# A change to a kernel

A Trainium2 kernel in raw Bass. Each change is traced through the code before it is run; then its result is given, and at the end why.

## The inputs

From the reference program:

~~~python
kernel_name = 'mk_decoder_preln_d2_seqx_r4_c4dda0'
~~~

The reference program's inputs, by name, type and shape:

~~~text
x: float32 [16, 100, 256]
ctx_1024: float32 [16, 361, 256]
mask_BxS2_ik1: int32 [16, 361]
L0_attn_ln1_g: float32 [256]
L0_attn_ln1_b: float32 [256]
L0_attn_Wq: float32 [256, 1024]
L0_attn_bq: float32 [1024]
L0_attn_Wk: float32 [256, 1024]
L0_attn_bk: float32 [1024]
L0_attn_Wv: float32 [256, 1024]
L0_attn_bv: float32 [1024]
L0_attn_Wg: float32 [256, 1024]
L0_attn_bg: float32 [1024]
L0_attn_decay_logit: float32 [16]
L0_attn_Wo: float32 [1024, 256]
L0_attn_bo: float32 [256]
L0_attn_ln2_g: float32 [256]
L0_attn_ln2_b: float32 [256]
L0_attn_W1: float32 [256, 1024]
L0_attn_b1: float32 [1024]
L0_attn_W2: float32 [1024, 256]
L0_attn_b2: float32 [256]
L0_xattn_Wq: float32 [256, 16, 64]
L0_xattn_bq: float32 [16, 64]
L0_xattn_Wk: float32 [256, 16, 64]
L0_xattn_bk: float32 [16, 64]
L0_xattn_Wv: float32 [256, 16, 64]
L0_xattn_bv: float32 [16, 64]
L0_xattn_Wo: float32 [16, 64, 256]
L0_xattn_bo: float32 [256]
L0_ffn_weight: float32 [256, 256]
L0_ffn_bias: float32 [256]
L0_ffn_delta_w: float32 [256, 8]
L0_ffn_delta_act: float32 [1]
L1_attn_W_attn: float32 [768, 256]
L1_attn_b_attn: float32 [768]
L1_attn_W_proj: float32 [256, 256]
L1_attn_b_proj: float32 [256]
L1_attn_rel_emb: float32 [32, 16]
L1_xattn_Wq: float32 [256, 256]
L1_xattn_Wk: float32 [256, 256]
L1_xattn_Wv: float32 [256, 256]
L1_ffn_w_gate: float32 [768, 256]
L1_ffn_w_up: float32 [768, 256]
L1_ffn_w_down: float32 [256, 768]
~~~

## The kernel

This version passes the check below. Parts that the changes do not touch are left out, as marked.

~~~python
from contextlib import ExitStack, contextmanager
import numpy as np
import concourse.bass as bass
from concourse import mybir
ALU = mybir.AluOpType
ACT = mybir.ActivationFunctionType
F32 = mybir.dt.float32
I32 = mybir.dt.int32
F32R = mybir.dt.float32r
AX_X = mybir.AxisListType.X
AXES_XY = mybir.AxisListType.XY
ds = bass.ds
B, T, D = 16, 100, 256
S = 361
P = 128
KD = D // P
H, DH = 16, 64
C = H * DH
KC = C // P
DH1 = D // H
G = 4
NG = B // G
N = G * T
I1 = 768
KI = I1 // P
BLOCK = 32
KS = [(k * P, min(P, S - k * P)) for k in range((S + P - 1) // P)]
NS = len(KS)
SP = S + S % 2
PI = 16
EPS = 1e-5
ROUND = 12582912.0
EXPONENT = 0x7F800000
BUCKETS, MAX_DISTANCE = 32, 128
LINE = 2 * T - 1
MASKED = -1e30
MASK_FILL = -99999.0
VECTORS = [("L0_attn_ln1_g", 2), ("L0_attn_ln1_b", 2), ("L0_attn_bq", 8), ("L0_attn_bk", 8), ("L0_attn_bv", 8),
# ... lines 39 to 44 left out
NV = _n
def chained(*parts):
    for part in parts:
        yield from part
def vec_col(vec, name, c):
    return vec[:, COL[name] + c:COL[name] + c + 1]
class Chain:
    def __init__(self, engine, sem):
        self.engine, self.sem, self.base, self.n = engine, sem, 0, 0
    def link(self, instruction):
        instruction.then_inc(self.sem, 1)
        self.n += 1
        self.engine.wait_ge(self.sem, self.base + self.n)
    @contextmanager
    def rounds(self, i, count, per, first=0):
        before = self.base + self.n
        self.base, self.n = i * per + (before - first * per), 0
        yield
        assert self.n == per, f"a round links {self.n} ops, not {per}"
        self.base, self.n = before + count * per, 0
def decoder_kernel(nc, a, out):
    with ExitStack() as ctx:
        def sem(name):
            return ctx.enter_context(nc.semaphore(name))
        def sb(name, shape, dt=F32, scope=ctx):
            return scope.enter_context(nc.sbuf_tensor(name, shape, dt))
        bank = [ctx.enter_context(nc.psum_tensor(f"bank{k}", [P, 512], F32)) for k in range(8)]
# ... lines 72 to 210 left out
        scratch = nc.dram_tensor("line_scratch", [H, LINE], F32, kind="Internal").ap()
# ... lines 212 to 229 left out
        ff_q, ff_t, ff_c, ff_mm, ff_x = sem("ff_q"), sem("ff_t"), sem("ff_c"), sem("ff_mm"), sem("ff_x")
        a1_zb, a1_qk, a1_sb, a1_s, a1_sum, a1_max = (sem("a1_zb"), sem("a1_qk"), sem("a1_sb"), sem("a1_s"), sem("a1_sum"),
                                                     sem("a1_max"))
        a1_exp, a1_t, a1_ca, a1_cd, a1_av = sem("a1_exp"), sem("a1_t"), sem("a1_ca"), sem("a1_cd"), sem("a1_av")
        a1_v, a1_vm, a1_rb = sem("a1_v"), sem("a1_vm"), sem("a1_rb")
        a1_y, a1_yt, a1_yc, a1_pr, a1_x, a1_ones = sem("a1_y"), sem("a1_yt"), sem("a1_yc"), sem("a1_pr"), sem("a1_x"), sem("a1_ones")
        xc_in = [sem(f"xc_in{r}") for r in range(G)]
# ... lines 237 to 247 left out
        VEC_DMAS = len(VECTORS) + 1
        BIAS_DMAS = 4 + 8
        RAW_DMAS = 9 + 2
        prep_all = {"transposes": 0}
        def quads():
            jobs = []
            for k in range(KD):
                jobs.append([(raw_attn[:, m, k * P:(k + 1) * P], None) for m in range(4)] + [("qk", k, 0)])
            jobs.append([(raw_attn[:, 4 + m, k * P:(k + 1) * P], None) for k in range(KD) for m in range(2)] + [("v", wv1, 0)])
            jobs.append([(raw_proj[:, m, k * P:(k + 1) * P], None) for k in range(KD) for m in range(2)] + [("v", wproj, 0)])
            jobs.append([(raw_v[:, m, k * P:(k + 1) * P], None) for k in range(KD) for m in range(2)] + [("v", wvx, 0)])
            for need, raw, dst in ((1, raw_up, wup), (2, raw_gate, wgate)):
                for k in range(KD):
                    jobs.append([(raw[:, m, k * P:(k + 1) * P], None) for m in range(4)] + [("cols", dst[:, k, 0:4 * P], need)])
                jobs.append([(raw[:, 4 + m, k * P:(k + 1) * P], None) for k in range(KD) for m in range(2)] + [("tail", dst, need)])
            for i in range(3):
                jobs.append([(raw_down[:, m, (2 * i + j) * P:(2 * i + j + 1) * P], None) for j in range(2) for m in range(2)]
                            + [("down", i, 3)])
            jobs.append([(raw_ffn[:, m, k * P:(k + 1) * P], None) for k in range(KD) for m in range(2)] + [("ffn", wffn, 4)])
            return jobs
        JOBS = quads()
        PAIRS, SETS = B // 2, range(8)
        SB, TB = [0, 1, 2, 3, 4, 7, 0, 1], [4, 7, 2, 3, 4, 7, 2, 3]
        TURN = {1: 3 * NG + 1, 2: 4 * NG + 2, 3: 4 * NG + 3, 4: 4 * NG + 4}
        HEAD = range(H)
        TAIL = {0: H - 3, 1: H - 2, 3: H - 1}
        def item_bank(n):
            return bank[(n + 1) % 3 if n < 8 else n - 5 if n < 10 else (n - 10) % 3]
        def copied(n, odd):
            return n + 1 if n < 10 else 10 + (n - 10) // 2 + (1 if (n - 10) % 2 >= odd else 0)
        COPIED = 13
        def pair(c, e):
            return slice(e * DH, (e + 1) * DH), 2 * c + e
        @block.sync
        def _(sp):
# ... lines 283 to 286 left out
            for name, n in VECTORS:
                r = COL[name]
                if name.startswith("L0_xattn"):
                    sp.dma_start(rows[r:r + n, :], a[name].rearrange("(c h) d -> c (h d)", h=2)).then_inc(vec_in, 16)
                else:
                    sp.dma_start(rows[r:r + n, :], a[name].rearrange("(c p) -> c p", p=P)).then_inc(vec_in, 16)
            sp.dma_start(logits[:], a["L0_attn_decay_logit"].rearrange("(c h) -> c h", h=2)).then_inc(vec_in, 16)
# ... lines 294 to 315 left out
            def load_ctx(b):
                src = a["ctx_1024"][b]
                for k, (k0, n) in enumerate(KS):
                    sp.dma_start(cx[0:n, k, :], src[..., k0:k0 + n, :] if len(src.shape) == 2 else src[:, k0:k0 + n, :]
                                 .rearrange("a s d -> s (a d)")).then_inc(cx_in, 16)
            sp.wait_ge(l0_open, NG + 1)
# ... lines 322 to 332 left out
            def load_1(b, r):
                src, m = a["ctx_1024"][b], a["mask_BxS2_ik1"][b]
                if len(src.shape) == 3:
                    src, m = src.rearrange("a s d -> (a s) d"), m.rearrange("a s -> (a s)")
                for k, (k0, n) in enumerate(KS):
                    sp.dma_start(xc[0:n, r, k, :], src[k0:k0 + n, :]).then_inc(xc_in[r], 16)
                sp.dma_start(mask_i[:, r, :], m.partition_broadcast(T)).then_inc(xc_in[r], 16)
# ... lines 340 to 379 left out
        def _(pe):
# ... lines 381 to 388 left out
            def transposes(banks, count):
                for k in range(KD):
                    for t in range(G):
                        mm = pe.transpose(bank[banks + k][:, t * T:(t + 1) * T], u[:, t, k * P:(k + 1) * P],
                                          ident[0:T, 0:T])
                    mm.then_inc(count, 1)
            def norm_transposes(n):
                with pe.Fori(0, NG) as g:
                    pe.wait_ge(ln_z[n], g + 1)
                    transposes(0, ln_t[n])
                    pe.wait_ge(ln_done[n], KD * g + KD)
            def all_transposes(n):
                for g in range(NG):
                    pe.wait_ge(ln_z[n], g + 1)
                    if g >= 2:
                        pe.wait_ge(ln_done[n], KD * (g - 1))
                    for k in range(KD):
                        for t in range(G):
                            mm = pe.transpose(bank[KD * (g % 2) + k][:, t * T:(t + 1) * T],
                                              z[:, G * g + t, k * P:(k + 1) * P], ident[0:T, 0:T])
                        mm.then_inc(ln_t[n], 1)
                pe.wait_ge(ln_done[n], KD * NG)
# ... lines 411 to 464 left out
            def split_matmul(o, wh, wl, mh, ml, start, stop):
                pe.matmul(o, wh, mh, start=start, stop=False)
                pe.matmul(o, wh, ml, start=False, stop=False)
                return pe.matmul(o, wl, mh, start=False, stop=stop)
            def context(k, o):
                for kt, (k0, r) in enumerate(KS):
                    mm = pe.transpose(o[:, k0:k0 + r], cx[0:r, kt, k * P:(k + 1) * P], ident[0:r, 0:r])
                mm.then_inc(xa_ct, 1)
            def transposed(b, j, first=False):
                pe.wait_ge(xa_p, H * b + j + 1)
                if j >= 2 or not first:
                    pe.wait_ge(xa_pT, H * b + j - 1)
                for kt, (k0, r) in enumerate(KS):
                    mm = pe.transpose(bank[3 + j % 2][0:r, kt * T:(kt + 1) * T], prob[:, j % 4, k0:k0 + r], ident[0:T, 0:T])
                mm.then_inc(xa_t, 1)
            def weighted(b, m, first=False):
                pe.wait_ge(xa_pT, H * b + 2 * m + 2)
                if m >= 2 or not first:
                    pe.wait_ge(xa_o, KC * b + m - 1)
                for kt, (k0, r) in enumerate(KS):
                    mm = pe.matmul(bank[5 + m % 2][:, 0:2 * T], vv[0:r, kt, m * P:(m + 1) * P], pT[0:r, m % 2, kt, :],
                                   start=(kt == 0), stop=(kt == NS - 1))
                mm.then_inc(xa_av, 1)
            def output_product(b, o=bank[7]):
                if b is not None:
                    pe.wait_ge(xa_oT, KC * b + KC)
                for m in range(KC):
                    mm = split_matmul(o[0:T, 0:D], oTh[:, m, :], oTl[:, m, :], wxoh[:, m, :], wxol[:, m, :], m == 0, m == KC - 1)
                mm.then_inc(xa_wo, 1)
            def batch(b, first, last):
                pe.wait_ge(xa_cl, KD * b + KD)
                for n in range(PI):
# ... lines 497 to 500 left out
                    elif n >= 13:
                        pe.wait_ge(*((xa_dve, COPIED * b + copied(n - 3, 1)) if n % 2 == 0
                                     else (xa_act, COPIED * b + copied(n - 3, 0))))
                    elif n < 3 and not first:
                        pe.wait_ge(xa_exp, H * b - 2 + n)
                    o = item_bank(n)
# ... lines 507 to 511 left out
                    elif n < 10:
                        for m in range(4):
                            cols = slice((4 * (n - 8) + m) * P, (4 * (n - 8) + m + 1) * P)
                            for k in range(KD):
                                mm = pe.matmul(o[:, m * T:(m + 1) * T], wxq[:, k, cols], zT[:, k, ds(T * b, T)],
                                               start=(k == 0), stop=(k == KD - 1))
                    else:
                        kt, h = divmod(n - 10, 2)
                        k0, r = KS[kt]
# ... lines 521 to 524 left out
                    mm.then_inc(xa_item, 1)
                    if not first:
                        if n in TAIL:
                            transposed(b - 1, TAIL[n])
# ... lines 529 to 532 left out
                for h in HEAD:
# ... lines 534 to 541 left out
                    split_matmul(bank[h % 3][0:T, 0:SP], qzh[:, h, :], qzl[:, h, :], kTh[:, h // 2, :], kTl[:, h // 2, :],
                                 True, True).then_inc(xa_s, 1)
                    if h >= 3:
                        transposed(b, h - 3, first)
                    if h >= 5 and h % 2:
                        weighted(b, h // 2 - 2, first)
                    if not last and h in (1, 7):
                        k = h // 6
                        if k == 0:
                            pe.wait_ge(cx_in, 16 * NS * b + 32 * NS)
                            pe.wait_ge(xa_x, b + 1)
                        else:
                            pe.wait_ge(xa_cl, KD * b + KD + 1)
                        context(k, bank[7])
            pe.wait_ge(wx_in, 64)
            pe.wait_ge(xa_zero, 5)
            pe.wait_ge(xa_wl, 3)
            pe.wait_ge(xa_wq, 3)
            output_product(None, bank[5])
            pe.wait_ge(cx_in, 16 * NS)
            context(0, bank[6])
            context(1, bank[7])
            pe.wait_ge(xa_x, 1)
            batch(0, True, False)
            with pe.Fori(1, B - 1) as b:
                batch(b, False, False)
            batch(B - 1, False, True)
            for j in TAIL.values():
                transposed(B - 1, j)
            weighted(B - 1, KC - 2)
            weighted(B - 1, KC - 1)
            output_product(B - 1)
            pe.wait_ge(xa_x, B + 1)
            with pe.Fori(0, NG) as g:
                pe.wait_ge(ff_q, g + 1)
                transposes(0, ff_t)
                pe.wait_ge(ff_c, KD * g + KD)
                pe.wait_ge(ff_x, g + 1)
                for t in range(G):
                    for k in range(KD):
                        mm = pe.matmul(bank[4 + t][0:T, 0:D], fqT[:, k, t * T:(t + 1) * T], wffn[:, k, :],
                                       start=(k == 0), stop=(k == KD - 1))
                    mm.then_inc(ff_mm, 1)
            pe.wait_ge(ff_x, NG + 1)
            all_transposes(2)
            pe.wait_ge(relb_in, 112)
            pe.wait_ge(bias_in, 16 * BIAS_DMAS)
            pe.wait_ge(a1_ones, 1)
            for j in range(4):
                mm = pe.matmul(bank[j][0:T, 0:4 * T], mirror[:], relb[:, j].rearrange("q c k -> q (c k)"), start=True, stop=True)
            mm.then_inc(a1_rb, 1)
            pe.wait_ge(a1_sb, 1)
            def queries_keys(i, r):
                w = (wq1, wk1)[r // 2]
                for m in range(2):
                    c = 2 * (r % 2) + m
                    for k in range(KD):
                        mm = pe.matmul(bank[r][:, m * 2 * T:(m + 1) * 2 * T], w[:, k, c * P:(c + 1) * P],
                                       zT[:, k, ds(2 * T * i, 2 * T)], start=(k == 0), stop=(k == KD - 1))
                        if m < 1 or k < KD - 1:
                            yield
                mm.then_inc(a1_qk, 1)
                yield
            def values(i):
                pe.wait_ge(a1_zb, i + 1)
                for p in range(2):
                    for k in range(KD):
                        mm = pe.matmul(bank[5][0:T, p * D:(p + 1) * D], zTb[:, k, p * T:(p + 1) * T], wv1[:, k, :],
                                       start=(k == 0), stop=(k == KD - 1))
                        if p < 1 or k < KD - 1:
                            yield
                mm.then_inc(a1_vm, 1)
                yield
            def weighted_values(p, between, every):
                for j in range(4):
                    for c in range(4):
                        h = 4 * c + j
                        mm = pe.matmul(bank[TB[p]][0:T, h * 17:(h + 1) * 17], p1T[:, p, 4 * j + c, :], v1[:, p, h, :],
                                       start=True, stop=True)
                        if j == 3 and c == 3:
                            mm.then_inc(a1_av, 1)
                        if (4 * j + c) % every == every - 1:
                            next(between, None)
            def outputs(i):
                pe.wait_ge(a1_y, 2 * i + 2)
                for p in range(2):
                    for k in range(KD):
                        mm = pe.transpose(bank[5][:, (2 * p + k) * T:(2 * p + k + 1) * T], y1[:, p, k * P:(k + 1) * P],
                                          ident[0:T, 0:T])
                mm.then_inc(a1_yt, 1)
                pe.wait_ge(a1_yc, i + 1)
                pe.wait_ge(a1_x, 2 * i + 1)
                for p in range(2):
                    for k in range(KD):
                        mm = pe.matmul(bank[6][0:T, p * D:(p + 1) * D], y1T[:, p, k, :], wproj[:, k, :],
                                       start=(k == 0), stop=(k == KD - 1))
                mm.then_inc(a1_pr, 1)
            def two_batches(i, first, last):
                pe.wait_ge(a1_sb, 4 * i + 5)
                for n in SETS:
                    p, j = divmod(n, 4)
                    if n == 4 and not first:
                        pe.wait_ge(a1_y, 2 * i)
                    if n >= 6:
                        pe.wait_ge(a1_sum, 8 * i + n - 5)
                    for c in range(4):
                        mm = pe.matmul(bank[SB[n]][0:T, c * T:(c + 1) * T], q1T[32 * j:32 * j + 32, c, p * T:(p + 1) * T],
                                       k1T[32 * j:32 * j + 32, c, p * T:(p + 1) * T], start=True, stop=True)
                    mm.then_inc(a1_s, 1)
                if not first:
                    pe.wait_ge(a1_v, i + 1)
                    outputs(i - 1)
                for n in SETS:
                    p, j = divmod(n, 4)
                    if n == 4 and not last:
                        for r in range(2):
                            pe.wait_ge(a1_sum, 8 * i + 7 + r)
                            for _ in queries_keys(i + 1, r):
                                pass
                    pe.wait_ge(a1_exp, 8 * i + n + 1)
                    if n < 2:
                        pe.wait_ge(a1_sum, 8 * i + n + 5)
                    if n >= 4:
                        pe.wait_ge((a1_ca, a1_cd)[n % 2], 4 * i + (n - 4) // 2 + 1)
                    for c in range(4):
                        mm = pe.transpose(bank[TB[n]][0:T, c * T:(c + 1) * T], s1[:, p, 4 * j + c, :], ident[0:T, 0:T])
                    mm.then_inc(a1_t, 1)
                pe.wait_ge(a1_ca, 4 * i + 3)
                pe.wait_ge(a1_cd, 4 * i + 2)
                if first:
                    pe.wait_ge(a1_v, i + 1)
                weighted_values(0, iter(()) if last else values(i + 1), 4)
                pe.wait_ge(a1_ca, 4 * i + 4)
                pe.wait_ge(a1_cd, 4 * i + 4)
                weighted_values(1, iter(()) if last else chained(queries_keys(i + 1, 2), queries_keys(i + 1, 3)), 2)
            for r in range(4):
                for _ in queries_keys(0, r):
                    pass
            for _ in values(0):
                pass
            two_batches(0, True, False)
            with pe.Fori(1, PAIRS - 1) as i:
                two_batches(i, False, False)
            two_batches(PAIRS - 1, False, True)
            outputs(PAIRS - 1)
            pe.wait_ge(a1_x, B + 1)
            all_transposes(3)
            with pe.Fori(0, NG) as g:
                for m in range(KD):
                    for k in range(KD):
                        mm = pe.matmul(bank[2 + m][:, 0:N], wqk[:, k, m * P:(m + 1) * P], zT[:, k, ds(N * g, N)],
                                       start=(k == 0), stop=(k == KD - 1))
                    mm.then_inc(x1_q, 1)
                for r in range(G):
                    pe.wait_ge(xc_in[r], 16 * (NS + 1) * g + 16 * (NS + 1))
                    if r >= 1:
                        pe.wait_ge(x1_ca, G * g + r)
                        pe.wait_ge(x1_cd, G * g + r)
                    for k in range(KD):
                        for kt, (k0, n) in enumerate(KS):
                            mm = pe.transpose(bank[k][:, k0:k0 + n], xc[0:n, r, kt, k * P:(k + 1) * P], ident[0:n, 0:n])
                        mm.then_inc(x1_t, 1)
                pe.wait_ge(x1_qc, KD * g + KD)
                for r in range(G):
                    pe.wait_ge(x1_ca, G * g + r + 1)
                    pe.wait_ge(x1_cd, G * g + r + 1)
                    if r >= 2:
                        pe.wait_ge(x1_m, G * g + r - 1)
                    for k in range(KD):
                        mm = pe.matmul(bank[4 + r % 2][0:T, 0:S], qxT[:, k, r * T:(r + 1) * T], xcT[:, r, k, :],
                                       start=(k == 0), stop=(k == KD - 1))
                    mm.then_inc(x1_s, 1)
                for r in range(G):
                    pe.wait_ge(x1_e, G * g + r + 1)
                    if r >= 2:
                        pe.wait_ge(x1_pc, G * g + r - 1)
                    for kt, (k0, n) in enumerate(KS):
                        mm = pe.transpose(bank[6 + r % 2][0:n, kt * T:(kt + 1) * T], sx[:, r, k0:k0 + n], ident[0:T, 0:T])
                    mm.then_inc(x1_pt, 1)
                for r in range(G):
                    pe.wait_ge(x1_pc, G * g + r + 1)
                    if r >= 2:
                        pe.wait_ge(x1_uc, G * g + r - 1)
                    for m in range(KD):
                        for kt, (k0, n) in enumerate(KS):
                            mm = pe.matmul(bank[r % 2][:, m * T:(m + 1) * T], xc[0:n, r, kt, m * P:(m + 1) * P],
                                           pxT[0:n, r, kt, :], start=(kt == 0), stop=(kt == NS - 1))
                    mm.then_inc(x1_u, 1)
                for r in range(G):
                    pe.wait_ge(x1_uc, G * g + r + 1)
                    if r >= 2:
                        pe.wait_ge(x1_x, G * g + r - 1)
                    for m in range(KD):
                        mm = pe.matmul(bank[2 + r % 2][0:T, 0:D], uxT[:, r, m, :], wvx[:, m, :],
                                       start=(m == 0), stop=(m == KD - 1))
                    mm.then_inc(x1_o, 1)
                pe.wait_ge(x1_x, G * g + G)
            def spread(n):
                rows_n = T if n == 0 else P
                pe.wait_ge(f1_am, n + 1)
                pe.transpose(bank[7][0:1, 0:rows_n], amax[0:rows_n, 60:61], ident[0:rows_n, 0:rows_n]).then_inc(f1_amt, 1)
                pe.wait_ge(f1_sc, n + 1)
                pe.matmul(bank[7][:, 256:257], ones[0:1, :], sc[0:1, 30:31], start=True, stop=True).then_inc(f1_scb, 1)
            spread(0)
            norm_transposes(4)
            for n, w in enumerate((wup, wgate)):
                with pe.Fori(0, NG) as g:
                    for m in range(KI):
                        for k in range(KD):
                            mm = pe.matmul(bank[m][:, 0:N], w[:, k, m * P:(m + 1) * P], zT[:, k, ds(N * g, N)],
# ... lines 752 to 767 left out
        def _(act):
            def deviation(turn):
                act.wait_ge(var_ready, turn)
                nc.scalar.activation(std, moments[:, :, 1], ACT.Sqrt, bias=eps[0:T, :]).then_inc(std_ready, 1)
            def column(name, c):
                return vec[:, COL[name] + c:COL[name] + c + 1]
            def norm_copies(n, first_turn, per):
                with act.Fori(0, NG) as g:
                    for r in range(per):
                        deviation(first_turn + per * g + r + 1)
                    for k in range(KD):
                        act.wait_ge(ln_t[n], KD * g + k + 1)
                        dst = zT[:, k, ds(N * g, N)]
                        if n == 0:
                            nc.scalar.activation(dst, bank[k][:, 0:N], ACT.Identity, scale=column("L0_attn_ln1_g", k),
                                                 bias=column("L0_attn_ln1_b", k)).then_inc(ln_done[n], 1)
                        else:
                            nc.scalar.copy(dst, bank[k][:, 0:N]).then_inc(ln_done[n], 1)
            act.wait_ge(vec_in, 16 * VEC_DMAS)
# ... lines 787 to 794 left out
            def all_copies(n, turn):
                act.wait_ge(var_ready, turn)
                nc.scalar.activation(std_all[:], moments_all[:, :, 1], ACT.Sqrt, bias=eps[0:T, :]).then_inc(std_ready, 1)
                for g in range(NG):
                    for k in range(KD):
                        act.wait_ge(ln_t[n], KD * g + k + 1)
                        nc.scalar.copy(zT[:, k, N * g:N * (g + 1)], bank[KD * (g % 2) + k][:, 0:N]).then_inc(ln_done[n], 1)
# ... lines 802 to 857 left out
            def probabilities(b, j, first=False):
                m = j // 2
                if j % 2 == 0 and (m >= 2 or not first):
                    act.wait_ge(xa_av, KC * b + m - 1)
                act.wait_ge(xa_t, H * b + j + 1)
                src = bank[3 + j % 2]
                half = slice((j % 2) * T, (j % 2 + 1) * T)
                nc.scalar.copy(pT[:, m % 2, 0:2, half], src[:, 0:2 * T].rearrange("p (k q) -> p k q", k=2))
                r = KS[2][1]
                nc.scalar.copy(pT[0:r, m % 2, 2, half], src[0:r, 2 * T:3 * T]).then_inc(xa_pT, 1)
            def heads_out(b, m, first=False):
                if m >= 2 or not first:
                    act.wait_ge(xa_oT, KC * b + m - 1)
                act.wait_ge(xa_av, KC * b + m + 1)
                nc.scalar.copy(pairs[:, m % 2, :], bank[5 + m % 2][:, 0:2 * T]).then_inc(xa_o, 1)
            def act_batch(b, first, last):
                if not first:
                    heads_out(b - 1, KC - 3)
                for n in range(PI):
                    o = item_bank(n)
                    if n < 10 or n % 2 == 0:
                        act.wait_ge(xa_item, PI * b + n + 1)
                    if n < 8:
# ... lines 881 to 886 left out
                                r, h = pair(c, e)
                                ins = nc.scalar.activation(qzh[r, h, :], o[r, m * T:(m + 1) * T], ACT.Identity,
                                                           bias=vec_col(vecs, "L0_xattn_bq", c)[r, :])
                        ins.then_inc(xa_act, 1)
                    elif n % 2 == 0:
                        kt = (n - 10) // 2
                        r = KS[kt][1]
                        nc.scalar.copy(vv[0:r, kt, 0:512], o[0:r, :]).then_inc(xa_act, 1)
                    if not first and n in TAIL:
                        probabilities(b - 1, TAIL[n])
                    if not first and n in (3, 6):
                        heads_out(b - 1, KC - 3 + n // 3)
                for h in HEAD:
                    if h >= 6 and h % 2 == 0:
                        heads_out(b, h // 2 - 3, first)
                    if h >= 3:
                        probabilities(b, h - 3, first)
                    if h >= 4:
                        act.wait_ge(xa_t, H * b + h - 3)
                    act.wait_ge(xa_max, H * b + h + 1)
                    nc.scalar.activation(prob[:, h % 4, :], bank[h % 3][0:T, 0:S], ACT.Exp, bias=nmx[:, h:h + 1],
                                         accum_out=psum_[:, h:h + 1]).then_inc(xa_exp, 1)
                    if not last and h in (2, 8):
                        k = h // 8
                        act.wait_ge(xa_ct, KD * b + KD + k + 1)
                        nc.scalar.copy(cxTh[:, k, 0:S], bank[7][:, 0:S]).then_inc(xa_ch, 1)
            for k in range(KD):
                act.wait_ge(xa_ct, k + 1)
                nc.scalar.copy(cxTh[:, k, 0:S], bank[6 + k][:, 0:S]).then_inc(xa_ch, 1)
            act_batch(0, True, False)
            with act.Fori(1, B - 1) as b:
                act_batch(b, False, False)
            act_batch(B - 1, False, True)
            heads_out(B - 1, KC - 3)
            for j in TAIL.values():
                probabilities(B - 1, j)
            heads_out(B - 1, KC - 2)
            heads_out(B - 1, KC - 1)
            with act.Fori(0, NG) as g:
                deviation(TURN[1] + g + 1)
                for k in range(KD):
                    act.wait_ge(ff_t, KD * g + k + 1)
                    nc.scalar.copy(fqT[:, k, :], bank[k][:, 0:N]).then_inc(ff_c, 1)
            all_copies(2, TURN[2])
            act.wait_ge(bias_in, 16 * BIAS_DMAS)
            nc.scalar.mul(bq1[:], bq1[:], DH1 ** -0.5).then_inc(act_link, 1)
            act.wait_ge(act_link, 3)
            act.wait_ge(a1_rb, 1)
            for j in range(4):
                ins = nc.scalar.copy(relb[:, j].rearrange("q c k -> q (c k)"), bank[j][0:T, 0:4 * T])
            ins.then_inc(a1_sb, 1)
            def queries_keys_out(i, r):
                dst, bias = ((q1T, bq1), (k1T, bk1))[r // 2]
                act.wait_ge(a1_qk, 4 * i + r + 1)
                for m in range(2):
                    c = 2 * (r % 2) + m
                    ins = nc.scalar.activation(dst[:, c, :], bank[r][:, m * 2 * T:(m + 1) * 2 * T], ACT.Identity,
                                               bias=bias[:, c:c + 1])
                ins.then_inc(a1_sb, 1)
            def features(i):
                nc.scalar.copy(zTb[:], zT[:, :, ds(2 * T * i, 2 * T)]).then_inc(a1_zb, 1)
            def outputs_copied(i):
                act.wait_ge(a1_yt, i + 1)
                nc.scalar.copy(y1T[:].rearrange("p b k q -> p (b k q)"), bank[5][:, 0:2 * KD * T]).then_inc(a1_yc, 1)
            def act_two_batches(i, first, last):
                for n in SETS:
                    p, j = divmod(n, 4)
                    act.wait_ge(a1_max, 8 * i + n + 1)
                    for h in range(4 * j, 4 * j + 4):
                        ins = nc.scalar.activation(s1[:, p, h, :], s1[:, p, h, :], ACT.Exp, bias=mx1[:, p, h:h + 1])
                    ins.then_inc(a1_exp, 1)
                    if n == 1 and not last:
                        act.wait_ge(a1_vm, i + 1)
                        features(i + 1)
                    if n == 4 and not first:
                        outputs_copied(i - 1)
                for n in SETS[::2]:
                    p, j = divmod(n, 4)
                    act.wait_ge(a1_t, 8 * i + n + 1)
                    nc.scalar.copy(p1T[:, p, 4 * j:4 * j + 4, :], bank[TB[n]][0:T, 0:4 * T]
                                   .rearrange("k (c q) -> k c q", c=4)).then_inc(a1_ca, 1)
                    if n == 2 and not last:
                        queries_keys_out(i + 1, 0)
                if not last:
                    for r in range(1, 4):
                        queries_keys_out(i + 1, r)
            for r in range(4):
                queries_keys_out(0, r)
            features(0)
            act_two_batches(0, True, False)
            with act.Fori(1, PAIRS - 1) as i:
                act_two_batches(i, False, False)
            act_two_batches(PAIRS - 1, False, True)
            outputs_copied(PAIRS - 1)
            all_copies(3, TURN[3])
            with act.Fori(0, NG) as g:
                for m in range(KD):
                    act.wait_ge(x1_q, KD * g + m + 1)
                    nc.scalar.copy(qxT[:, m, :], bank[2 + m][:, 0:N]).then_inc(x1_qc, 1)
                for r in range(G):
                    act.wait_ge(x1_t, KD * (G * g + r) + 1)
                    nc.scalar.copy(xcT[:, r, 0, :], bank[0][:, 0:S]).then_inc(x1_ca, 1)
                for r in range(G):
                    act.wait_ge(x1_m, G * g + r + 1)
                    nc.scalar.activation(sx[:, r, :], sx[:, r, :], ACT.Exp, bias=nmx2[:, r:r + 1],
                                         accum_out=sum2[:, r:r + 1]).then_inc(x1_e, 1)
                for r in range(G):
                    act.wait_ge(x1_pt, G * g + r + 1)
                    src = bank[6 + r % 2]
                    nc.scalar.copy(pxT[:, r, 0:2, :], src[:, 0:2 * T].rearrange("p (k q) -> p k q", k=2))
                    n = KS[2][1]
                    nc.scalar.copy(pxT[0:n, r, 2, :], src[0:n, 2 * T:3 * T]).then_inc(x1_pc, 1)
                for r in range(G):
                    act.wait_ge(x1_u, G * g + r + 1)
                    nc.scalar.copy(uxT[:, r], bank[r % 2][:, 0:KD * T].rearrange("p (k q) -> p k q", k=KD)).then_inc(x1_uc, 1)
            act.wait_ge(var_ready, TURN[4])
            nc.scalar.activation(std_all[:], moments_all[:, :, 1], ACT.Sqrt, bias=eps[0:T, :]).then_inc(std_ready, 1)
            with act.Fori(0, NG) as g:
                for k in range(KD):
                    act.wait_ge(ln_t[4], KD * g + k + 1)
                    nc.scalar.copy(zT[:, k, ds(N * g, N)], bank[k][:, 0:N]).then_inc(ln_done[4], 1)
            for n, dst in enumerate((up, gt)):
                with act.Fori(0, NG) as g:
                    for m in range(KI):
                        act.wait_ge(f1_mm, KI * NG * n + KI * g + m + 1)
                        nc.scalar.copy(dst[:, m, ds(N * g, N)], bank[m][:, 0:N]).then_inc(f1_ca, 1)
            def rounded(turn, g, col):
                part = gt[:, :, ds(N * g, N)]
                nc.scalar.activation(part, part, ACT.Identity, scale=sc[:, col:col + 1], bias=sc[:, 32:33]).then_inc(f1_r, 1)
            def sigmoid(g):
                act.wait_ge(f1_g, g + 1)
                act.wait_ge(f1_p, g + 1)
                nc.scalar.activation(tm[:, 0], gt[:, :, ds(N * g, N)], ACT.Sigmoid).then_inc(act_link, 1)
                act.wait_ge(act_link, g + 4)
                nc.scalar.activation(tm[:, 0], tm[:, 0], ACT.Identity, scale=65536.0, bias=sc[:, 32:33]).then_inc(f1_sig, 1)
            act.wait_ge(f1_ca, 2 * KI * NG)
            act.wait_ge(f1_k, 1)
            rounded(0, 0, 10)
            with act.Fori(0, NG - 1) as g:
                rounded(0, g + 1, 10)
                sigmoid(g)
# ... lines 1028 to 1033 left out
        def _(dve):
# ... lines 1035 to 1051 left out
            def all_rows(turn):
                for b in range(B):
                    ins = nc.vector.bn_stats(stats_all[:, b, :], x[:, b, :])
                link(ins)
                for b in range(B):
                    ins = nc.vector.bn_aggr(moments_all[:, b, :], stats_all[:, b, :])
                ins.then_inc(var_ready, 1)
                dve.wait_ge(std_ready, turn)
                link(nc.vector.reciprocal(rstd_all[:], std_all[:]))
            def all_normalized(group):
                for b in range(G * group, G * group + G):
                    ins = nc.vector.tensor_scalar(z[:, b, :], x[:, b, :], moments_all[:, b, 0:1], rstd_all[:, b:b + 1],
                                                  ALU.subtract, ALU.mult)
                return ins
            def row_of(tensor, g, t):
                return tensor[:, ds(G * g + t, 1), :].rearrange("p a d -> p (a d)")
            def norm(n):
                all_rows(TURN[n])
                for g in range(NG):
                    all_normalized(g).then_inc(ln_z[n], 1)
            def blocks(ap):
                return ap.rearrange("p (n e) -> p n e", e=BLOCK)
            def over(ap, n):
                return ap.unsqueeze(2).broadcast_to([ap.shape[0], n, BLOCK])
            def fp4(src, n, scale, inv, va, vb, by):
                link(nc.vector.tensor_reduce(scale, blocks(src), AX_X, ALU.max, apply_absolute_value=True))
                link(nc.vector.tensor_scalar(scale, scale, 1e-30, None, ALU.max))
                link(nc.vector.tensor_scalar(inv.bitcast(I32), scale.bitcast(I32), EXPONENT, None, ALU.bitwise_and))
                link(by())
                link(nc.vector.reciprocal(inv, scale))
                link(nc.vector.tensor_tensor(blocks(va), blocks(src), over(inv, n), ALU.mult))
                link(nc.vector.tensor_scalar(va, va, 6.0, -6.0, ALU.min, ALU.max))
                link(nc.vector.tensor_scalar(vb.bitcast(I32), va.bitcast(I32), EXPONENT, None, ALU.bitwise_and))
                link(nc.vector.tensor_scalar(vb, vb, 1.0, ROUND / 2, ALU.max, ALU.mult))
                link(nc.vector.tensor_tensor(va, va, vb, ALU.add))
                link(nc.vector.tensor_tensor(va, va, vb, ALU.subtract))
# ... lines 1088 to 1147 left out
            norm(1)
            def rest(dst, src, high, bias=None):
                if bias is None:
                    return nc.vector.tensor_tensor(dst, src, high.bitcast(F32), ALU.subtract)
                return nc.vector.scalar_tensor_tensor(dst, src, bias, high.bitcast(F32), ALU.add, ALU.subtract)
            def normalized(b, j):
                dve.wait_ge(xa_exp, H * b + j + 1)
                link(nc.vector.reciprocal(rsum[:, j:j + 1], psum_[:, j:j + 1]))
                nc.vector.tensor_scalar(prob[:, j % 4, :], prob[:, j % 4, :], rsum[:, j:j + 1], None,
                                        ALU.mult).then_inc(xa_p, 1)
            def added(b):
                dve.wait_ge(xa_wo, b + 2)
                row = x[:, ds(b, 1), :].rearrange("p a d -> p (a d)")
                link(nc.vector.tensor_tensor(row, bank[7][0:T, 0:D], row, ALU.add))
                nc.vector.tensor_tensor(row, row, bo1[:], ALU.add).then_inc(xa_x, 1)
            def dve_batch(b, first, last):
                if not first:
                    normalized(b - 1, H - 2)
                    normalized(b - 1, H - 1)
                for n in range(PI):
# ... lines 1168 to 1182 left out
                    elif n % 2:
                        kt = (n - 10) // 2
                        r = KS[kt][1]
                        nc.vector.tensor_copy(vv[0:r, kt, 512:1024], o[0:r, :]).then_inc(xa_dve, 1)
                    if not first and n == 11:
                        added(b - 1)
                for h in HEAD:
# ... lines 1190 to 1192 left out
                    nc.vector.tensor_reduce(nmx[:, h:h + 1], bank[h % 3][0:T, 0:S], AX_X, ALU.max,
                                            negate=True).then_inc(xa_max, 1)
                    if not last and h in (3, 9):
                        k = h // 9
                        dve.wait_ge(xa_ch, KD * b + KD + k + 1)
                        rest(cxTl[:, k, 0:S], bank[7][:, 0:S], cxTh[:, k, 0:S]).then_inc(xa_cl, 1)
            dve.wait_ge(xa_zero, 5)
            dve.wait_ge(wx_in, 64)
            nc.vector.tensor_scalar(wxq[:], wxq[:], DH ** -0.5, None, ALU.mult).then_inc(xa_wq, 1)
            bv = vec[:, COL["L0_xattn_bv"]:COL["L0_xattn_bv"] + KC]
            bv = bv.unsqueeze(2).broadcast_to([P, KC, T])
# ... lines 1204 to 1223 left out
            def quantized(g):
                link(layer_norm(lambda t: row_of(x, g, t), lambda t: u[:, t, :], TURN[1] + g + 1))
                flat = u[:].rearrange("p t d -> p (t d)")
                n = G * D // BLOCK
                fp4(flat, n, fscale[:], finv[:], fa[:], fb[:],
                    lambda: nc.vector.tensor_scalar(fscale[:], finv[:], 0.25, act_scale[0:T, 0:1], ALU.mult, ALU.mult))
                nc.vector.tensor_tensor(blocks(flat), blocks(fa[:]), over(fscale[:], n), ALU.mult).then_inc(ff_q, 1)
            def products_added(g):
                for t in range(G):
                    dve.wait_ge(ff_mm, G * g + t + 1)
                    row = row_of(x, g, t)
                    link(nc.vector.tensor_tensor(row, bank[4 + t][0:T, 0:D], row, ALU.add))
                    ins = nc.vector.tensor_tensor(row, row, bffn[:], ALU.add)
                ins.then_inc(ff_x, 1)
# ... lines 1238 to 1250 left out
            def values_out(i):
                dve.wait_ge(a1_vm, i + 1)
                for p in range(2):
                    ins = nc.vector.tensor_tensor(v1[:, p, :, 0:DH1], heads(bank[5][0:T, p * D:(p + 1) * D]), heads(bv1[:]),
                                                  ALU.add)
                ins.then_inc(a1_v, 1)
            def outputs_added(i):
                dve.wait_ge(a1_pr, i + 1)
                for p in range(2):
                    row = x[:, ds(2 * i + p, 1), :].rearrange("p a d -> p (a d)")
                    link(nc.vector.tensor_tensor(row, bank[6][0:T, p * D:(p + 1) * D], row, ALU.add))
                    nc.vector.tensor_tensor(row, row, bproj[:], ALU.add).then_inc(a1_x, 1)
            def dve_two_batches(i, first, last):
                for n in range(len(SETS) + 1):
                    if n < len(SETS):
                        p, j = divmod(n, 4)
                        dve.wait_ge(a1_s, 8 * i + n + 1)
                        nc.vector.tensor_tensor(s1[:, p, 4 * j:4 * j + 4, :], bank[SB[n]][0:T, 0:4 * T]
                                                .rearrange("q (c k) -> q c k", c=4), relb[:, j], ALU.add).then_inc(a1_sum, 1)
# ... lines 1270 to 1274 left out
                for n in SETS[1::2]:
                    p, j = divmod(n, 4)
                    if n == 5 and not first:
                        outputs_added(i - 1)
                    dve.wait_ge(a1_t, 8 * i + n + 1)
                    nc.vector.tensor_copy(p1T[:, p, 4 * j:4 * j + 4, :], bank[TB[n]][0:T, 0:4 * T]
                                          .rearrange("k (c q) -> k c q", c=4)).then_inc(a1_cd, 1)
                for p in range(2):
                    dve.wait_ge(a1_av, 2 * i + p + 1)
                    av = bank[TB[p]][0:T, 0:H * (DH1 + 1)].rearrange("q (h e) -> q h e", h=H)
                    link(nc.vector.reciprocal(rs1[:, p], av[:, :, DH1]))
                    nc.vector.tensor_tensor(heads(y1[:, p]), av[:, :, 0:DH1], rs1[:, p].unsqueeze(2).broadcast_to([T, H, DH1]),
                                            ALU.mult).then_inc(a1_y, 1)
                if not last:
                    values_out(i + 1)
            dve.sem_inc(a1_x, 1)
            dve.wait_ge(a1_sb, 1)
            values_out(0)
            dve_two_batches(0, True, False)
            with dve.Fori(1, PAIRS - 1) as i, chain.rounds(i, PAIRS - 2, 4, 1):
                dve_two_batches(i, False, False)
            dve_two_batches(PAIRS - 1, False, True)
            outputs_added(PAIRS - 1)
            dve.wait_ge(a1_x, B + 1)
            norm(3)
            with dve.Fori(0, NG) as g, chain.rounds(g, NG, 4 * G):
                for r in range(G):
                    dve.wait_ge(xc_in[r], 16 * (NS + 1) * g + 16 * (NS + 1))
                    link(nc.vector.tensor_scalar(mask_f[:, r], mask_i[:, r], 0.0, None, ALU.not_equal))
                    nc.vector.tensor_scalar(mask_n[:, r], mask_f[:, r], 1.0, -MASK_FILL, ALU.subtract,
                                            ALU.mult).then_inc(x1_mask, 1)
# ... lines 1306 to 1322 left out
            def common_scale(n, rows_n, unit=1.0):
                part = (lambda r: unit) if isinstance(unit, float) else (lambda r: unit[0:r, :])
                dve.wait_ge(f1_amt, n + 1)
                link(nc.vector.tensor_reduce(sc[0:1, 31:32], bank[7][0:1, 0:rows_n], AX_X, ALU.max))
                link(nc.vector.tensor_scalar(sc[0:1, 31:32], sc[0:1, 31:32], part(1), 1.0 / 32767.0, ALU.mult, ALU.mult))
                nc.vector.tensor_scalar(sc[0:1, 30:31], sc[0:1, 31:32], 1e-12, None, ALU.max).then_inc(f1_sc, 1)
                dve.wait_ge(f1_scb, n + 1)
                link(nc.vector.tensor_copy(sc[:, n:n + 1], bank[7][:, 256:257]))
                link(nc.vector.reciprocal(sc[:, 8 + n:9 + n], sc[:, n:n + 1]))
                link(nc.vector.tensor_scalar(sc[:, 16 + n:17 + n], sc[:, 8 + n:9 + n], part(P), None, ALU.mult))
            def quantize(dst, src, mid, n):
                r = src.shape[0]
                link(nc.vector.tensor_scalar(mid, src, sc[0:r, 8 + n:9 + n], ROUND, ALU.mult, ALU.add))
                link(nc.vector.tensor_scalar(mid, mid, ROUND, 32767.0, ALU.subtract, ALU.min))
                return nc.vector.tensor_scalar(dst, mid, -32768.0, sc[0:r, n:n + 1], ALU.max, ALU.mult)
# ... lines 1338 to 1348 left out
            def widest(src, col):
                return nc.vector.tensor_reduce(amax[:, ds(col, 1)], src, AXES_XY, ALU.max, apply_absolute_value=True)
            def all_widest(first):
                nc.vector.tensor_reduce(amax[:, 60:61], amax[:, first:first + NG], AX_X, ALU.max).then_inc(f1_am, 1)
# ... lines 1353 to 1356 left out
            def unrounded(part):
                return nc.vector.tensor_scalar(part, part, ROUND, 32767.0, ALU.subtract, ALU.min)
            all_widest(0)
            common_scale(1, P)
            with dve.Fori(0, NG) as g, chain.rounds(g, NG, 4):
                part = cols(up, g)
                link(nc.vector.tensor_scalar(part, part, sc[:, 9:10], ROUND, ALU.mult, ALU.add))
                link(unrounded(part))
                link(nc.vector.tensor_scalar(part, part, -32768.0, None, ALU.max))
                dve.wait_ge(f1_ca, KI * NG + KI * g + KI)
                link(widest(cols(gt, g), g + NG))
# ... lines 1368 to 1371 left out
            def gate_quantized(g):
                dve.wait_ge(f1_r, g + 1)
                part = cols(gt, g)
                link(unrounded(part))
                nc.vector.tensor_scalar(part, part, -32768.0, sc[:, 2:3], ALU.max, ALU.mult).then_inc(f1_g, 1)
            def gated(g):
                part = cols(gt, g)
                dve.wait_ge(f1_sig, g + 1)
                link(nc.vector.tensor_scalar(tm[:, 0], tm[:, 0], ROUND, 0.0, ALU.subtract, ALU.max))
                nc.vector.scalar_tensor_tensor(part, tm[:, 0], 65535.0, part, ALU.min, ALU.mult).then_inc(f1_p, 1)
                dve.wait_ge(f1_p, g + 2)
                link(widest(part, g + 2 * NG))
# ... lines 1384 to 1413 left out
def bucket_table():
    distance = np.arange(LINE) - (T - 1)
    back = np.maximum(-distance, 0)
    exact = BUCKETS // 2
    far = exact + (np.log(np.maximum(back, 1) / exact) / np.log(MAX_DISTANCE / exact) * (BUCKETS - exact)).astype(np.int64)
    bucket = np.where(back < exact, back, np.minimum(far, BUCKETS - 1))
    table = np.zeros((BUCKETS + 1, LINE), np.float32)
    table[bucket, np.arange(LINE)] = 1.0
    table[BUCKETS] = np.where(distance > 0, MASKED, 0.0)
    return table
_INS = ["x", "ctx_1024", "mask_BxS2_ik1"] + ["L0_attn_" + n for n in (
# ... lines 1425 to 1429 left out
def kernel(**inputs):
# ... lines 1431 to 1440 left out
    for name, v in data.items():
        arrays[f"in_{name}_dram"] = v
        aps[name] = nc.dram_tensor(f"in_{name}_dram", v.shape, _mybir.dt.from_np(v.dtype), kind="ExternalInput").ap()
    out = nc.dram_tensor("out_dram", (B, T, D), F32, kind="ExternalOutput").ap()
# ... lines 1445 to 1448 left out
~~~

## The check

Each version is built for the chip and then run in the instruction-level simulator with its race detector on. The run must end, and the outputs must be finite and agree with the reference within bounds. A version can fail by a data race, a semaphore race, a deadlock, NaN or inf, wrong values, a read of memory that it has not written, or a refusal by the build. The simulator fills memory that was never written with NaN and refuses most reads of bytes that still belong to an earlier tile. The race detector takes semaphore waits and drains, with what follows from them, as order. Queue order serves between TensorE's matmuls and transposes, except in the row-tile case below; on another engine it does not order a compute instruction's write after an earlier compute instruction's read, whatever the distance. It also counts as data races, when nothing orders them, two engines on one PSUM bank and 32-partition quadrant, reads included; two matmuls from different row tiles of one tiling mode into one bank and quadrant; and two Pool instructions in which different Q7 cores both read or both write the same 16 partitions, the cores being counted from each operand's start partition. A wait on an engine's compute instruction covers its earlier compute instructions. Most reads of SBUF or PSUM bytes last written under another tensor's name are refused, padding included.

## Change 1, to the kernel above

~~~diff
--- before.py
+++ after.py
@@ -604,6 +604,8 @@
                 yield
             def values(i):
                 pe.wait_ge(a1_zb, i + 1)
+                if not isinstance(i, int) or i > 0:
+                    pe.wait_ge(a1_v, i)
                 for p in range(2):
                     for k in range(KD):
                         mm = pe.matmul(bank[5][0:T, p * D:(p + 1) * D], zTb[:, k, p * T:(p + 1) * T], wv1[:, k, :],
@@ -622,21 +624,29 @@
                             mm.then_inc(a1_av, 1)
                         if (4 * j + c) % every == every - 1:
                             next(between, None)
-            def outputs(i):
+            def outputs_transposed(i):
                 pe.wait_ge(a1_y, 2 * i + 2)
+                pe.wait_ge(a1_v, i + 1)
                 for p in range(2):
                     for k in range(KD):
                         mm = pe.transpose(bank[5][:, (2 * p + k) * T:(2 * p + k + 1) * T], y1[:, p, k * P:(k + 1) * P],
                                           ident[0:T, 0:T])
                 mm.then_inc(a1_yt, 1)
+            def outputs_projected(i):
                 pe.wait_ge(a1_yc, i + 1)
                 pe.wait_ge(a1_x, 2 * i + 1)
                 for p in range(2):
                     for k in range(KD):
                         mm = pe.matmul(bank[6][0:T, p * D:(p + 1) * D], y1T[:, p, k, :], wproj[:, k, :],
                                        start=(k == 0), stop=(k == KD - 1))
+                        if p < 1 or k < KD - 1:
+                            yield
                 mm.then_inc(a1_pr, 1)
+                yield
             def two_batches(i, first, last):
+                if not first:
+                    outputs_transposed(i - 1)
+                between = chained(iter(()) if first else outputs_projected(i - 1), iter(()) if last else values(i + 1))
                 pe.wait_ge(a1_sb, 4 * i + 5)
                 for n in SETS:
                     p, j = divmod(n, 4)
@@ -647,10 +657,10 @@
                     for c in range(4):
                         mm = pe.matmul(bank[SB[n]][0:T, c * T:(c + 1) * T], q1T[32 * j:32 * j + 32, c, p * T:(p + 1) * T],
                                        k1T[32 * j:32 * j + 32, c, p * T:(p + 1) * T], start=True, stop=True)
-                    mm.then_inc(a1_s, 1)
-                if not first:
-                    pe.wait_ge(a1_v, i + 1)
-                    outputs(i - 1)
+                        if c == 3:
+                            mm.then_inc(a1_s, 1)
+                        if n and c % 2:
+                            next(between, None)
                 for n in SETS:
                     p, j = divmod(n, 4)
                     if n == 4 and not last:
@@ -666,14 +676,12 @@
                     for c in range(4):
                         mm = pe.transpose(bank[TB[n]][0:T, c * T:(c + 1) * T], s1[:, p, 4 * j + c, :], ident[0:T, 0:T])
                     mm.then_inc(a1_t, 1)
-                pe.wait_ge(a1_ca, 4 * i + 3)
-                pe.wait_ge(a1_cd, 4 * i + 2)
-                if first:
-                    pe.wait_ge(a1_v, i + 1)
-                weighted_values(0, iter(()) if last else values(i + 1), 4)
                 pe.wait_ge(a1_ca, 4 * i + 4)
                 pe.wait_ge(a1_cd, 4 * i + 4)
-                weighted_values(1, iter(()) if last else chained(queries_keys(i + 1, 2), queries_keys(i + 1, 3)), 2)
+                pe.wait_ge(a1_v, i + 1)
+                between = iter(()) if last else chained(queries_keys(i + 1, 2), queries_keys(i + 1, 3))
+                for p in range(2):
+                    weighted_values(p, between, 4)
             for r in range(4):
                 for _ in queries_keys(0, r):
                     pass
@@ -683,7 +691,9 @@
             with pe.Fori(1, PAIRS - 1) as i:
                 two_batches(i, False, False)
             two_batches(PAIRS - 1, False, True)
-            outputs(PAIRS - 1)
+            outputs_transposed(PAIRS - 1)
+            for _ in outputs_projected(PAIRS - 1):
+                pass
             pe.wait_ge(a1_x, B + 1)
             all_transposes(3)
             with pe.Fori(0, NG) as g:
@@ -949,17 +959,17 @@
                 act.wait_ge(a1_yt, i + 1)
                 nc.scalar.copy(y1T[:].rearrange("p b k q -> p (b k q)"), bank[5][:, 0:2 * KD * T]).then_inc(a1_yc, 1)
             def act_two_batches(i, first, last):
+                if not first:
+                    outputs_copied(i - 1)
+                if not last:
+                    act.wait_ge(a1_vm, i + 1)
+                    features(i + 1)
                 for n in SETS:
                     p, j = divmod(n, 4)
                     act.wait_ge(a1_max, 8 * i + n + 1)
                     for h in range(4 * j, 4 * j + 4):
                         ins = nc.scalar.activation(s1[:, p, h, :], s1[:, p, h, :], ACT.Exp, bias=mx1[:, p, h:h + 1])
                     ins.then_inc(a1_exp, 1)
-                    if n == 1 and not last:
-                        act.wait_ge(a1_vm, i + 1)
-                        features(i + 1)
-                    if n == 4 and not first:
-                        outputs_copied(i - 1)
                 for n in SETS[::2]:
                     p, j = divmod(n, 4)
                     act.wait_ge(a1_t, 8 * i + n + 1)
~~~

### Trace

1. The hunks, in order.
 - `values(i)`: adds `pe.wait_ge(a1_v, i)` for i > 0. Touches bank 5.
 - `outputs` becomes `outputs_transposed(i)` (bank 5, y1, waits a1_y and now `a1_v, i + 1`, increments a1_yt) and the generator `outputs_projected(i)` (bank 6, y1T, waits a1_yc and a1_x, increments a1_pr).
 - `two_batches` start: calls `outputs_transposed(i - 1)` and builds `between` from the projection and `values(i + 1)`.
 - Score loop: `next(between, None)` at n >= 1 for c = 1 and 3. The old `pe.wait_ge(a1_v, i + 1)` and `outputs(i - 1)` are removed.
 - `two_batches` tail: one wait for a1_ca and a1_cd at 4i+4, then a1_v at i+1, and both weighted products fed by `queries_keys`.
 - After the loops: the split pair of output functions is called for PAIRS - 1.
 - `act_two_batches`: `outputs_copied(i - 1)` and `features(i + 1)` move to the start.

2. Values of a1_v. `values_out(i)` increments it once with `ins.then_inc(a1_v, 1)`. `values_out(0)` runs before `dve_two_batches(0)`, giving 1. `values_out(i + 1)` stands at the end of `dve_two_batches(i)`, giving i+2. So "bank 5 holding values(k) has been read" means a1_v >= k+1. The wait in `values(i)` is a1_v >= i, which covers `values_out(i - 1)`. For values(1) that is a1_v >= 1, met by values_out(0). The Python guard adds the wait for register expressions and leaves it out for i = 0. This wait is right for its purpose.

3. How far does `between` run? n = 1..7 with two calls each gives 14 calls. `outputs_projected` yields 3 + 1 = 4 times and `values` yields 3 + 1 = 4 times. For i = 0 four are used, for a middle trip eight, for i = 7 four. All matmuls and their increments are therefore emitted within the score loop, none lost.

4. Can the PE stall for ever at `values(i + 1)`? At i = 0 it waits for a1_zb >= 2. ACT has done features(0), then waits for a1_vm >= 1, which values(0) gives, and does features(1), so a1_zb reaches 2. At i = 3 the PE first issues the transposes (a1_yt = 3). ACT's `outputs_copied(2)` waits for a1_yt >= 3 and gives a1_yc = 3. Then ACT waits for a1_vm >= 4, from values(3) in the previous trip, and copies features(4). The PE's projection waits for a1_yc >= 3 and for a1_x >= 5, which is 1 from `sem_inc` plus 4 from outputs_added(0) and (1). Those ran by the end of dve_two_batches(2). The cycle does not close.

5. zTb is one buffer. `features(i + 1)` overwrites it after a1_vm >= i+1, which is the completion of values(i), its last reader. Likewise y1T is rewritten by `outputs_copied(i - 1)` after a1_yt >= i, and TensorE completes matmuls in program order, so the earlier projection is finished. Both accesses are ordered.

6. Now bank 5 at the start of a trip. Does `outputs_transposed(i - 1)` wait for the reader of what bank 5 holds? The lines are `pe.wait_ge(a1_y, 2 * i + 2)` and `pe.wait_ge(a1_v, i + 1)`, where the function's own i is the caller's i - 1. At the caller's i = 1 they become a1_y >= 2 and a1_v >= 1. What bank 5 holds then is values(1), issued in the score loop of two_batches(0). Its reader is `values_out(1)`, whose increment brings a1_v to 2.

7. a1_v >= 1 was already met by values_out(0), long before. The removed code waited for `a1_v, i + 1` in the caller's frame, that is 2 for caller i = 1. Moving the wait into the callee lowered the threshold by one.

8. Does another wait cover it? The DVE order in dve_two_batches(0) ends with:
 - the p = 0 and p = 1 products, `.then_inc(a1_y, 1)`, bringing a1_y to 2;
 - then `values_out(1)`, which reads `bank[5][0:T, p * D:(p + 1) * D]` twice.
 
 The a1_y >= 2 wait covers the second product and what precedes it, not the reads behind it. PE's tail in two_batches(0) waits for a1_ca 4, a1_cd 4 and a1_v >= 1. The interleaved `queries_keys(1, 2)` and `(1, 3)` carry no wait. `pe.wait_ge(a1_sb, 4 * i + 5)` comes after the transposes, and ACT's side has no wait on a1_v. Nothing orders DVE's read of values(1) before the PE's transposes into bank 5.

9. A middle trip, i = 4: the waits are a1_y >= 8 and a1_v >= 4. values_out(4) produces a1_v = 5. The gap is the same. At i = 7 the waits are a1_y >= 14 and a1_v >= 7, where values_out(7) produces 8. The final `outputs_transposed(7)` waits for a1_v >= 8, and no values(8) exists, so that one is covered.

10. How real is the overlap? DVE issues values_out(1) immediately behind the product that releases the PE, since its a1_vm >= 2 has been met since the score loop. The PE, having finished its weighted products, is parked on a1_y >= 2 and starts the transposes on the same event. Both touch bank 5, partitions 0 to 99 on the DVE side and all 128 on the PE side, so quadrants 0 to 3 are shared. The Trainium skill's PSUM page states that a TensorE write and a VectorE access in one bank and quadrant at once raise a collision, and that a write there must be guarded by a semaphore. Besides, the transpose overwrites columns 0 to 399 that values_out(1) still has to add into v1, so the values could also be lost.

11. The remaining places, briefly. Bank 5 from the transposes to values(i + 1): the projection waits for a1_yc >= i first, and a1_yc is the copy out of bank 5; closed for i >= 1. Bank 6: the wait for a1_x at 2i+1 covers the previous outputs_added; closed. Banks 4 and 7 in the weighted products: TB[4] and TB[5] were copied by a1_ca 4i+3 and a1_cd 4i+3, and the waits are at 4i+4. Banks 2 and 3 for `queries_keys` 2 and 3: TB[6] and TB[7] are copied at a1_ca and a1_cd 4i+4; closed. Sixteen calls at `every` = 4 make 4 per p, 8 in all, against 4 + 4 yields, so both generators finish. v1 is rewritten only after a1_av.

12. The lines left out of dve_two_batches lie between the score addition and the second loop. They do not stand between the a1_y increment and `values_out(i + 1)`, and PE's waits ahead of the transposes take nothing at or behind that read, so they cannot add the missing order, nor do they need to be known.

13. Weighing: one fault, an off-by-one threshold on a1_v in `outputs_transposed`, present in trips 1 to 7. No hang or build refusal is found ahead of it. Wrong values could follow from the same fault, but the detector should see the unordered bank 5 access first. The forecast is a data race on bank 5 between the DVE reads in values_out(1) and the PE transposes of outputs_transposed(0).

Verdict before the run: it fails with a data race (chance of passing: 4 in 100).

### Result

The version failed with a data race.

~~~text
PsumBankConflict: PSUM bank conflict (core 0): PE WRITE(bank5) and the earlier DVE READ(bank5) both use PSUM bank 5, partitions 0-31, and nothing orders them: the earlier instruction is DVE instruction #2054 and engine PE is only synchronized with DVE instructions through #2052.
Prior Instruction I-5831 : DVE TensorTensor out=[dt.float32@v1_set+272:[[544, 100], [17, 16], [1, 16]]] in=[dt.float32@bank5_set+256:[[512, 100], [1, 256]], dt.float32@bv1_set:[[256, 100], [1, 256]]] op=AluOpType.add  update:S[a1_v]++1
Current Instruction I-2163 :  PE Matmult wait:S[a1_v]>=R[PE_PE___fori_2150_i_snap_2153] out=[dt.float32@bank5_set:[[512, 128], [1, 100]]] in=[dt.float32@ident_set:[[128, 100], [1, 100]], dt.float32@y1_set:[[512, 100], [1, 128]]] start_tensor_calc=True stop_tensor_calc=True is_transpose=True tile_size=(128, 128) tile_position=(0, 0) 
~~~

## Trying a fix

Steps 6 to 8 found this fault. DVE #2054, reading `bank5_set+256` and incrementing a1_v, is the p = 1 addition of `values_out`. PE's printed a1_v wait is one count short, leaving PE synchronized only through #2052. The caller must wait for `i + 1`; raising the callee's own threshold would hang `outputs_transposed(PAIRS - 1)`.

~~~diff
--- before.py
+++ after.py
@@ -646,4 +646,5 @@
             def two_batches(i, first, last):
                 if not first:
+                    pe.wait_ge(a1_v, i + 1)
                     outputs_transposed(i - 1)
                 between = chained(iter(()) if first else outputs_projected(i - 1), iter(()) if last else values(i + 1))
~~~

At caller i the wait covers `values_out(i)`, the last reader of bank 5 before the transposes, in trips 1 to 7. It cannot hang: `values(i)` is issued in the previous score loop, so DVE reaches i + 1 without this trip of the PE. The callee's lower wait becomes redundant inside the loop and still suits the final call. The remaining risk is a second race in the moved ACT work or left-out lines; the recounted orders of banks, zTb and y1T look closed. Chance of passing: 93 in 100.

The patched version passed the check.

The run confirms that the raised wait closes the bank 5 race and that no second fault stops the check; the patched version was not run on a chip. The patch cures the fault and keeps the whole change. It gives up the overlap of the transposes with `values_out(i)`, which was the race itself; the score matmuls queued behind the transposes wait with them. The callee's `pe.wait_ge(a1_v, i + 1)` is now redundant even in the final call, since the tail already waits for 8, and could be deleted.

## Why change 1 failed

The rule is that PE may rewrite bank 5 only when its last reader is ordered before the write, here by a wait on the count that this reader brings, taken in the frame of the trip that issues the write. Before the change, `pe.wait_ge(a1_v, i + 1)` stood in `two_batches`, in the caller's frame, ahead of `outputs(i - 1)`.

Results on a chip could be harmed (not run). The Trainium skill's PSUM page says that a TensorE write and a VectorE read at once in one bank and quadrant collide, with wrong data possible.

The trace in hindsight. Steps 6 to 8 decided it and hold, and steps 9 and 10 recount correctly.

The first run confirms the reader and the bank. The no-deadlock reasoning of step 4 is borne out by the patched version, which ran to its end. Step 12 names the left-out lines and rests on their position only.

To carry over. When a semaphore wait moves from a caller into a helper called with a shifted index such as `i - 1`, recompute its threshold in the caller's trip and check that it still covers the last access that must come before the work it guards, here the last reader of the PSUM bank being rewritten.
